# A change to a kernel

A Trainium2 kernel in Tile for eight cores. Each change is traced through the code before it is run; then its result is given, and at the end why.

## The inputs

From the reference program:

~~~python
kernel_name = 'mk_adaln_d1_jaxref_r8_e8062f'
~~~

The reference program's inputs, by name, type and shape, before any split over the cores:

~~~text
L0_attn_src: bfloat16 [4, 1024, 128]
L0_attn_ln1_g: bfloat16 [128]
L0_attn_ln1_b: bfloat16 [128]
L0_attn_ln2_g: bfloat16 [128]
L0_attn_ln2_b: bfloat16 [128]
L0_attn_W1: bfloat16 [128, 512]
L0_attn_b1: bfloat16 [512]
L0_attn_W2: bfloat16 [512, 128]
L0_attn_b2: bfloat16 [128]
L0_ffn_gate_w: bfloat16 [8, 128]
L0_ffn_w1: bfloat16 [8, 512, 128]
L0_ffn_b1: bfloat16 [8, 512]
L0_ffn_w2: bfloat16 [8, 128, 512]
L0_ffn_b2: bfloat16 [8, 128]
L0_ffn_sw1: bfloat16 [512, 128]
L0_ffn_sb1: bfloat16 [512]
L0_ffn_sw2: bfloat16 [128, 512]
L0_ffn_sb2: bfloat16 [128]
L0_c: bfloat16 [4, 128]
L0_wmod: bfloat16 [128, 768]
~~~

## The kernel

This version passes the check below.

~~~python
import numpy as np
import ml_dtypes
from concourse import bass, mybir
from concourse.libnrt import (
    PhysicalAddress,
    get_dma_mask_from_physical,
    logical_to_physical_core_id,
)
BF = mybir.dt.bfloat16
F32 = mybir.dt.float32
I32 = mybir.dt.int32
ACT = mybir.ActivationFunctionType
OP = mybir.AluOpType
AX = mybir.AxisListType
ET = mybir.EngineType
def input_shard_spec():
    return {
        "L0_attn_src": (("core_a", "core_b"), None, None),
        "L0_c": (("core_a", "core_b"), None),
    }
def _consts():
    ident = np.eye(128, dtype=np.float32)
    a = np.arange(128)[:, None]
    b = np.arange(64)[None, :]
    band = ((b <= a) & (a <= b + 64)).astype(np.float32)
    perm = np.zeros((2, 128, 128), np.float32)
    nsum = np.zeros((2, 128, 128), np.float32)
    for t in range(2):
        for gg in range(2):
            for r in range(32):
                perm[t, 32 * (2 * t + gg) + r, 64 * gg + r] = 1.0
            for i in range(4):
                head = 4 * (2 * t + gg) + i
                nsum[t, 8 * head : 8 * head + 8, 64 * gg + 32 + i] = -1.0
    mean = np.eye(128, dtype=np.float32)
    mean[127, :] = -1.0
    mean[:, 127] = 0.0
    wide = np.concatenate([ident, band, -1.0e30 * (1.0 - band), perm[0], perm[1], nsum[0], nsum[1], mean], axis=1)
    r = np.arange(128)
    cols = np.zeros((128, 12), np.float32)
    for gg in range(2):
        for i in range(4):
            q = r - 64 * gg
            cols[:, 4 * gg + i] = ((q >= 8 * i) & (q < 8 * i + 8)) | (q == 32 + i)
    q = r % 64
    cols[:, 8] = q < 32
    cols[:, 9] = (q >= 32) & (q < 36)
    cols[:, 10] = r < 127
    cols[:, 11] = r == 127
    par = np.zeros((2, 128, 10), np.float32)
    for h in range(2):
        t = 64 * np.arange(8)[None, :] + np.arange(128)[:, None]
        ok = (t >= 32) & (t < 544)
        if h == 1:
            ok |= t < 32
        else:
            ok |= t >= 544
        par[h, :, :8] = ok
        par[h, :, 8] = h
        par[h, :, 9] = 1 - h
    wide = np.concatenate([wide.astype(ml_dtypes.bfloat16), cols.view(ml_dtypes.bfloat16)], axis=1)
    return wide, par.reshape(256, 10)
def kernel(tc, ins, outs):
    nc = tc.nc
    V, S, G, T, Y = nc.vector, nc.scalar, nc.gpsimd, nc.tensor, nc.sync
    out = outs[0]
    wide_np, par_np = _consts()
    wide_d = nc.inline_tensor(wide_np, name="k_wide")
    par_d = nc.inline_tensor(par_np, name="k_par")
    x = ins["L0_attn_src"].rearrange("b s d -> (b s) d")
    pid = V.partition_id()
    hb = pid % 2
    with (
        tc.sbuf_pool(name="sb", bufs=1) as sb,
        tc.psum_pool(name="ps", bufs=1) as ps,
    ):
        BUFS = {"big": 2, "hd": 2, "o": 1, "y": 1, "tp0": 1, "tp1": 1}
        def bank(shape, tag, dt=F32):
            return ps.tile(shape, dt, name="ps_" + tag, tag=tag, bufs=BUFS[tag])
        def tp_tile(h, shape):
            return bank(shape, "tp%d" % h, BF)
        xm = sb.tile([128, 4, 128], BF, name="xm")
        xa = sb.tile([128, 8, 128], BF, name="xa")
        xh = sb.tile([64, 128], BF, name="xh")
        par2 = sb.tile([128, 2, 10], F32, name="par2")
        par = sb.tile([128, 10], F32, name="par")
        wide = sb.tile([128, 920], BF, name="wide")
        kc = sb.tile([128, 10], F32, name="kc")
        onec = sb.tile([128, 1], BF, name="onec")
        SEL = sb.tile([128, 2, 2, 128], BF, name="SEL")
        ccol = sb.tile([128, 1], BF, name="ccol")
        wmod = sb.tile([128, 768], BF, name="wmod")
        rst = sb.tile([14, 128], BF, name="rst")
        bflat = sb.tile([1, 9, 512], BF, name="bflat")
        e127 = sb.tile([1, 128], BF, name="e127")
        b2a = sb.tile([9, 128], BF, name="b2a")
        b2r = sb.tile([1, 128], BF, name="b2r")
        g2b = sb.tile([128, 2, 128], BF, name="g2b")
        W1 = sb.tile([128, 512], BF, name="W1")
        W2 = sb.tile([128, 4, 128], BF, name="W2")
        w1T = sb.tile([128, 9, 512], BF, name="w1T")
        w2T = sb.tile([128, 4, 9, 128], BF, name="w2T")
        every = sb.tile([128, 7, 2, 2, 128], BF, name="every")
        G.memset(kc[:, 0:1], float(np.exp(-1.0)))
        G.memset(kc[:, 1:2], 1e-5)
        G.memset(kc[:, 2:4], -0.5)
        for k, v in enumerate((1.0, 0.0, 1.0, 0.0, 1.44, 0.09)):
            G.memset(kc[:, 4 + k : 5 + k], v)
        G.memset(onec[:], 1.0)
        G.memset(e127[:], 0.0)
        G.memset(e127[:, 127:128], 1.0)
        G.memset(SEL[:], 0.0)
        S.preload_act_table_set("natural_log_exp_and_others")
        def row(name):
            return ins[name].rearrange("(a d) -> a d", a=1)
        Y.dma_start(out=xa[:], in_=x.rearrange("(i p) d -> p i d", p=128))
        Y.dma_start(out=xh[:], in_=x[480:544, :])
        Y.dma_start(out=par2[:], in_=par_d.rearrange("(h p) n -> p h n", h=2))
        S.dma_start(out=ccol[:], in_=ins["L0_c"].rearrange("a (p o) -> p (a o)", o=1))
        S.dma_start(out=wmod[:], in_=ins["L0_wmod"][:, :])
        S.dma_start(out=wide[:], in_=wide_d[:, :])
        def load_w1(lo, hi):
            src = ins["L0_ffn_sw1"][:, :] if lo == 8 else ins["L0_ffn_w1"][lo:hi].rearrange("e f d -> (e f) d")
            Y.dma_start_transpose(out=w1T[:, lo:hi, :].rearrange("p e f -> p (e f)").unsqueeze(1), in_=src)
        def load_w2(lo, hi):
            src = ins["L0_ffn_sw2"][:, :] if lo == 8 else ins["L0_ffn_w2"][lo:hi].rearrange("e d f -> (e d) f")
            Y.dma_start_transpose(out=w2T[:, :, lo:hi, :].rearrange("p c e d -> p c (e d)"), in_=src)
        load_w1(8, 9)
        Y.dma_start(out=bflat[:, 8, :], in_=row("L0_ffn_sb1"))
        Y.dma_start(out=bflat[:, 0:8, :], in_=ins["L0_ffn_b1"].rearrange("(a e) f -> a e f", a=1))
        load_w1(0, 2)
        load_w2(8, 9)
        Y.dma_start(out=g2b[:, 0, :], in_=ins["L0_attn_ln2_g"][:].partition_broadcast(128))
        Y.dma_start(out=g2b[:, 1, :], in_=ins["L0_attn_ln2_b"][:].partition_broadcast(128))
        Y.dma_start(out=b2a[0:8, :], in_=ins["L0_ffn_b2"][:, :])
        Y.dma_start(out=b2a[8:9, :], in_=row("L0_ffn_sb2"))
        Y.dma_start(out=b2r[:], in_=row("L0_attn_b2"))
        Y.dma_start(out=rst[0:1, :], in_=row("L0_attn_ln1_g"))
        Y.dma_start(out=rst[1:2, :], in_=row("L0_attn_ln1_b"))
        Y.dma_start(out=rst[2:10, :], in_=ins["L0_ffn_gate_w"][:, :])
        Y.dma_start(out=rst[10:14, :], in_=ins["L0_attn_b1"].rearrange("(c p) -> c p", p=128))
        Y.dma_start(out=W1[:], in_=ins["L0_attn_W1"][:, :])
        Y.dma_start(out=W2[:], in_=ins["L0_attn_W2"].rearrange("(c p) d -> p c d", p=128))
        load_w2(0, 2)
        load_w1(2, 8)
        load_w2(2, 8)
        cols = wide[:, 896:920].bitcast(F32)
        mean = wide[:, 768:896]
        ident = wide[:, 0:128]
        band = wide[:, 128:192]
        negb = wide[:, 192:256]
        perm = [wide[:, 256:384], wide[:, 384:512]]
        nsum = [wide[:, 512:640], wide[:, 640:768]]
        def rstd(out_, var):
            S.activation(out=out_, in_=var, func=ACT.Ln, bias=kc[0 : out_.shape[0], 1:2])
            S.activation(out=out_, in_=out_, func=ACT.Exp, scale=-0.5)
        def stats(mv, src, name):
            p = src.shape[0]
            st = sb.tile([128, 6], F32, name=name)
            V.bn_stats(out=st[0:p, :], in_=src)
            V.bn_aggr(out=mv, in_=st[0:p, :])
        th = sb.tile([128, 1], F32, name="th")
        sil = sb.tile([128, 3], BF, name="sil")
        mv1 = sb.tile([128, 5, 2], F32, name="mv1")
        rs1 = sb.tile([128, 5], F32, name="rs1")
        nm1 = sb.tile([128, 5], F32, name="nm1")
        st1 = sb.tile([128, 5, 6], F32, name="st1")
        xn = sb.tile([128, 4, 128], BF, name="xn")
        xnh = sb.tile([64, 128], BF, name="xnh")
        cs = sb.tile([128, 4], F32, name="cs")
        halo = sb.tile([128, 2, 2], F32, name="halo")
        lim = sb.tile([128, 2], F32, name="lim")
        okb = sb.tile([128, 2], BF, name="okb")
        oki = sb.tile([1, 1], I32, name="oki")
        hT = [sb.tile([128, 320], BF, name="hT%d" % h) for h in range(2)]
        sq = [sb.tile([128, 256], BF, name="sq%d" % h) for h in range(2)]
        rows = sb.tile([128, 2, 128], F32, name="rows")
        arow = sb.tile([128, 2, 128], F32, name="arow")
        G.tensor_tensor(out=th[:], in0=kc[:, 0:1], in1=ccol[:], op=OP.pow)
        with tc.manual_schedule(engines={ET.DVE, ET.Activation, ET.PE}):
            V.memset(mv1[:, 4, :], 1.0)
            V.tensor_copy(out=xm[:], in_=xa[:, bass.ds(hb * 4, 4), :])
            V.bn_stats(out=st1[:, 0, :], in_=xm[:, 0, :])
            V.bn_stats(out=st1[:, 1, :], in_=xm[:, 1, :])
            V.tensor_scalar(out=th[:], in0=th[:], scalar1=1.0, scalar2=None, op0=OP.add)
            V.bn_stats(out=st1[0:64, 4, :], in_=xh[:])
            V.reciprocal(out=th[:], in_=th[:])
            V.bn_stats(out=st1[:, 2, :], in_=xm[:, 2, :])
            V.tensor_tensor(out=sil[:, 0:1], in0=ccol[:], in1=th[:], op=OP.mult)
            V.tensor_tensor(out=th[:], in0=ccol[:], in1=th[:], op=OP.mult)
            V.bn_stats(out=st1[:, 3, :], in_=xm[:, 3, :])
            V.tensor_tensor(out=th[:], in0=th[:], in1=sil[:, 0:1], op=OP.subtract)
            V.bn_aggr(out=mv1[:, 0, :], in_=st1[:, 0, :])
            V.bn_aggr(out=mv1[:, 1, :], in_=st1[:, 1, :])
            V.tensor_copy(out=sil[:, 1:2], in_=th[:])
            V.bn_aggr(out=mv1[0:64, 4, :], in_=st1[0:64, 4, :])
            V.bn_aggr(out=mv1[:, 2, :], in_=st1[:, 2, :])
            V.tensor_tensor(out=sil[:, 2:3], in0=th[:], in1=sil[:, 1:2], op=OP.subtract)
            V.bn_aggr(out=mv1[:, 3, :], in_=st1[:, 3, :])
            rstd(rs1[:], mv1[:, :, 1])
            modp = bank([128, 4], "o")
            for k, src in enumerate((1, 0, 4, 3)):
                for q in range(3):
                    T.matmul(modp[:, k : k + 1], lhsT=wmod[:, 128 * src : 128 * src + 128], rhs=sil[:, q : q + 1], start=(q == 0), stop=(q == 2))
            V.tensor_copy(out=par[:], in_=par2[:, bass.ds(hb, 1), :].rearrange("p a n -> p (a n)"))
            V.scalar_tensor_tensor(out=nm1[:], in0=mv1[:, :, 0], scalar=-1.0, in1=rs1[:], op0=OP.mult, op1=OP.mult)
            V.tensor_scalar(out=xn[:, 0, :], in0=xm[:, 0, :], scalar1=mv1[:, 0, 0:1], scalar2=rs1[:, 0:1], op0=OP.subtract, op1=OP.mult)
            V.tensor_scalar(out=xn[:, 1, :], in0=xm[:, 1, :], scalar1=mv1[:, 1, 0:1], scalar2=rs1[:, 1:2], op0=OP.subtract, op1=OP.mult)
            for i in (2, 3):
                S.activation(out=xn[:, i, :], in_=xm[:, i, :], func=ACT.Identity, scale=rs1[:, i : i + 1], bias=nm1[:, i : i + 1])
            V.tensor_tensor(out=cs[:], in0=modp[:], in1=kc[:, 4:8], op=OP.add)
            V.tensor_scalar(out=xnh[:], in0=xh[:], scalar1=mv1[0:64, 4, 0:1], scalar2=rs1[0:64, 4:5], op0=OP.subtract, op1=OP.mult)
            V.tensor_tensor(out=lim[:], in0=cs[:, 0:2], in1=cs[:, 0:2], op=OP.mult)
            V.tensor_tensor(out=okb[:], in0=lim[:], in1=kc[:, 8:10], op=OP.is_le)
            Mx = sb.tile([128, 128], BF, name="Mx")
            G.tensor_scalar(out=Mx[:], in0=mean, scalar1=cs[:, 2:3], scalar2=None, op0=OP.mult)
            G.tensor_copy(out=Mx[:, 127:128], in_=cs[:, 3:4])
            for s_ in range(2):
                V.tensor_scalar(out=halo[:, s_, :], in0=cs[:, 0:2], scalar1=par[:, 8 + s_ : 9 + s_], scalar2=None, op0=OP.mult)
            okp = bank([1, 1], "y")
            tp = tp_tile(0, [128, 576])
            tph = tp[:, 512:576]
            for i in range(2):
                T.transpose(tp[:, 128 * i : 128 * i + 128], xn[:, i, :], ident)
            T.transpose(tph, xnh[:], wide[0:64, 0:64])
            T.transpose(tp[:, 256:384], xn[:, 2, :], ident)
            T.matmul(okp[:], lhsT=okb[:, 0:1], rhs=onec[:], start=True, stop=False)
            T.matmul(okp[:], lhsT=okb[:, 1:2], rhs=onec[:], start=False, stop=True)
            T.transpose(tp[:, 384:512], xn[:, 3, :], ident)
            tphs = tph[:, bass.ds(32 - hb * 32, 32)]
            V.tensor_copy(out=oki[:], in_=okp[:])
            V.tensor_scalar(out=hT[0][:, 32:320], in0=tp[:, 0:288], scalar1=cs[:, 0:1], scalar2=cs[:, 1:2], op0=OP.mult, op1=OP.add)
            V.tensor_scalar(out=hT[0][:, 0:32], in0=tphs, scalar1=halo[:, 0, 0:1], scalar2=halo[:, 0, 1:2], op0=OP.mult, op1=OP.add)
            V.tensor_tensor(out=sq[0][:], in0=hT[0][:, 32:288], in1=hT[0][:, 32:288], op=OP.mult)
            S.activation(out=sq[1][:], in_=tp[:, 256:512], func=ACT.Square, scale=cs[:, 0:1], bias=cs[:, 1:2])
            S.activation(out=hT[1][:, 0:288], in_=tp[:, 224:512], func=ACT.Identity, scale=cs[:, 0:1], bias=cs[:, 1:2])
            ops0 = [bank([128, 320], "big") for _ in range(2)]
            for t in range(2):
                T.matmul(ops0[t][:], lhsT=perm[t], rhs=hT[0][:], start=True, stop=False)
        def fold(e, tag, eng):
            wp = bank([128, 512], tag)
            T.matmul(wp[:], lhsT=Mx[:], rhs=w1T[:, e, :], start=True, stop=False)
            T.matmul(wp[:], lhsT=e127[:], rhs=bflat[:, e, :], start=False, stop=True)
            if eng is None:
                return wp
            eng(out=w1T[:, e, :], in_=wp[:])
        okr = nc.values_load(oki[0:1, 0:1], engines=[ET.PE, ET.DVE, ET.Pool], min_val=0, max_val=256)
        with tc.If(okr < 256):
            hm = sb.tile([128, 16], F32, name="hm")
            V.tensor_reduce(out=hm[:], in_=ident.rearrange("p (h d) -> p h d", d=8), axis=AX.X, op=OP.add)
            neg = sb.tile([128, 192], F32, name="neg")
            G.memset(neg[:], 0.0)
            G.affine_select(out=neg[:], in_=neg[:], pattern=[[1, 192]], compare_op=OP.is_ge, fill=-3.0e38, base=0, channel_multiplier=-1)
            G.affine_select(out=neg[:], in_=neg[:], pattern=[[-1, 192]], compare_op=OP.is_ge, fill=-3.0e38, base=64, channel_multiplier=1)
            for h in range(2):
                for i in range(2):
                    mx = sb.tile([128, 16], F32, name="mx", tag="mx", bufs=2)
                    for hd in range(16):
                        hq = sb.tile([128, 128], BF, name="hq", tag="hq", bufs=2)
                        V.tensor_scalar(out=hq[:], in0=hT[h][:, 32 + 128 * i : 160 + 128 * i], scalar1=hm[:, hd : hd + 1], scalar2=None, op0=OP.mult)
                        sc = bank([128, 192], "hd")
                        T.matmul(sc[:], lhsT=hq[:], rhs=hT[h][:, 128 * i : 128 * i + 192], start=True, stop=True)
                        sm = sb.tile([128, 192], F32, name="sm", tag="sm", bufs=2)
                        V.tensor_tensor(out=sm[:], in0=sc[:], in1=neg[:], op=OP.add)
                        V.tensor_reduce(out=mx[:, hd : hd + 1], in_=sm[:], axis=AX.X, op=OP.max)
                    mf = sb.tile([128, 16, 8], BF, name="mf", tag="mf", bufs=2)
                    V.memset(mf[:], 0.0)
                    V.tensor_copy(out=mf[:, :, 0], in_=mx[:])
                    mt = tp_tile(1, [128, 128])
                    T.transpose(mt[:], mf[:].rearrange("p h d -> p (h d)"), ident)
                    V.tensor_copy(out=sq[h][:, 128 * i : 128 * i + 128], in_=mt[:])
        mv2 = [sb.tile([128, 2, 2], F32, name="mv2%d" % h) for h in range(2)]
        KA = [sb.tile([128, 2, 320], BF, name="KA%d" % h) for h in range(2)]
        QR = [sb.tile([128, 2, 256], BF, name="QR%d" % h) for h in range(2)]
        QX = [sb.tile([128, 2, 8, 256], BF, name="QX%d" % h) for h in range(2)]
        VW = [sb.tile([128, 4, 16, 9], BF, name="VW%d" % h) for h in range(2)]
        def keys(h, t, src):
            S.activation(out=KA[h][:, t, :], in_=src[:], func=ACT.Identity, scale=cols[:, 8:9], bias=cols[:, 9:10])
        def expand(h, i):
            if h == 0 and i == 7:
                S.activation(out=QX[h][:, :, i, :], in_=QR[h][:], func=ACT.Identity, scale=cols[:, i : i + 1])
            else:
                V.tensor_scalar(out=QX[h][:, :, i, :], in0=QR[h][:], scalar1=cols[:, i : i + 1], scalar2=None, op0=OP.mult)
        def values_t(h):
            tpv = tp_tile(1 - h, [128, 4, 128])
            for j in range(4):
                T.transpose(tpv[:, j, :], hT[h][:, 64 * j : 64 * j + 128], ident)
            return tpv
        def values(h, tpv):
            V.tensor_copy(out=VW[h][:, :, :, 0:8], in_=tpv[:].rearrange("p j (h d) -> p j h d", d=8))
            G.tensor_copy(out=VW[h][:, :, :, 8], in_=par[:, 4 * h : 4 * h + 4].unsqueeze(2).to_broadcast([128, 4, 16]))
        def score(h, u):
            j, t = divmod(u, 2)
            big = bank([128, 8, 64], "big")
            pe_mask = h == 0 or t == 0
            T.matmul(big[:], lhsT=KA[h][:, t, 64 * j : 64 * j + 128], rhs=QX[h][:, t, :, 64 * j : 64 * j + 64], start=True, stop=not pe_mask)
            P2 = sb.tile([128, 8, 64], BF, name="P2", tag="P2", bufs=6)
            if pe_mask:
                T.matmul(big[:], lhsT=ident, rhs=negb.unsqueeze(1).to_broadcast([128, 8, 64]), start=False, stop=True)
                S.activation(out=P2[:], in_=big[:], func=ACT.Exp)
            else:
                P = sb.tile([128, 8, 64], BF, name="P", tag="P", bufs=3)
                S.activation(out=P[:], in_=big[:], func=ACT.Exp)
                V.tensor_tensor(out=P2[:], in0=P[:], in1=band.unsqueeze(1).to_broadcast([128, 8, 64]), op=OP.mult)
            return P2
        def weigh(h, u, P2, oT):
            j, t = divmod(u, 2)
            for i in range(4):
                pr = 4 * t + i
                T.matmul(
                    oT[:, j % 2, pr, :],
                    lhsT=P2[:, 2 * i : 2 * i + 2, :].rearrange("p a q -> p (a q)"),
                    rhs=VW[h][:, j, 2 * pr : 2 * pr + 2, :].rearrange("p a d -> p (a d)"),
                    start=True, stop=True,
                )
        def normalise(h, ti, oT):
            rden = sb.tile([128, 2, 8, 2], F32, name="rden%d%d" % (h, ti))
            att = sb.tile([128, 2, 8, 2, 8], BF, name="att%d%d" % (h, ti))
            o5 = oT[:].rearrange("p w a (b d) -> p w a b d", d=9)
            V.reciprocal(out=rden[:], in_=o5[:, :, :, :, 8])
            for w in range(2):
                V.tensor_tensor(out=att[:, w], in0=o5[:, w, :, :, 0:8], in1=rden[:, w].unsqueeze(3).to_broadcast([128, 8, 2, 8]), op=OP.mult)
            return att
        def merge(h, ti, att, y1):
            T.matmul(y1[:, ti, :], lhsT=hT[h][:, 32 + 128 * ti : 160 + 128 * ti], rhs=ident, start=True, stop=False)
            for hp in range(2):
                dst = y1[:, ti, :].rearrange("p (a b d) -> p a b d", b=2, d=8)[:, :, hp, :]
                for w in range(2):
                    T.matmul(dst, lhsT=SEL[:, w, hp, :], rhs=att[:, w, :, hp, :], start=False, stop=(w == 1 and hp == 1))
            stats(mv2[h][:, ti, :], y1[:, ti, :], "st2%d%d" % (h, ti))
        def rstd2(out_, mv, name):
            if name.endswith("0"):
                return rstd(out_, mv[:, :, 1])
            ve = sb.tile([128, 2], F32, name=name)
            G.tensor_scalar(out=ve[:], in0=mv[:, :, 1], scalar1=1e-5, scalar2=None, op0=OP.add)
            G.tensor_tensor(out=out_, in0=ve[:], in1=kc[:, 2:4], op=OP.pow)
        acc = [sb.tile([128, 2, 128], F32, name="acc%d" % h) for h in range(2)]
        xT = [sb.tile([128, 256], BF, name="xT%d" % h) for h in range(2)]
        h4T = [sb.tile([128, 256], BF, name="h4T%d" % h) for h in range(2)]
        def chain(h, y1):
            rs2 = sb.tile([128, 2], F32, name="rs2%d" % h)
            rstd2(rs2[:], mv2[h], "ve2%d" % h)
            xn2 = sb.tile([128, 2, 128], BF, name="xn2%d" % h)
            tp2 = tp_tile(h, [128, 2, 128])
            for i in range(2):
                V.tensor_scalar(out=xn2[:, i, :], in0=y1[:, i, :], scalar1=mv2[h][:, i, 0:1], scalar2=rs2[:, i : i + 1], op0=OP.subtract, op1=OP.mult)
                T.transpose(tp2[:, i, :], xn2[:, i, :], ident)
            x1T = sb.tile([128, 256], BF, name="x1T%d" % h)
            V.tensor_scalar(out=x1T[:], in0=tp2[:].rearrange("p i n -> p (i n)"), scalar1=RT[:, 0:1], scalar2=RT[:, 1:2], op0=OP.mult, op1=OP.add)
            f1 = sb.tile([128, 4, 256], BF, name="f1%d" % h)
            for c2 in range(2):
                big = bank([128, 2, 256], "big" if h else "hd")
                for u in range(2):
                    c = 2 * c2 + u
                    T.matmul(big[:, u, :], lhsT=W1[:, 128 * c : 128 * c + 128], rhs=x1T[:], start=True, stop=True)
                    if u:
                        S.activation(out=f1[:, c, :], in_=big[:, u, :], func=ACT.Relu, bias=BT[:, c : c + 1])
                    else:
                        V.tensor_scalar(out=f1[:, c, :], in0=big[:, u, :], scalar1=BT[:, c : c + 1], scalar2=0.0, op0=OP.add, op1=OP.max)
            y2 = bank([128, 2, 128], "big" if h else "y")
            mv3 = sb.tile([128, 2, 2], F32, name="mv3%d" % h)
            rs3 = sb.tile([128, 2], F32, name="rs3%d" % h)
            for i in range(2):
                T.matmul(y2[:, i, :], lhsT=ones[:], rhs=b2r[:], start=True, stop=False)
                T.matmul(y2[:, i, :], lhsT=x1T[:, 128 * i : 128 * i + 128], rhs=ident, start=False, stop=False)
                for c in range(4):
                    T.matmul(y2[:, i, :], lhsT=f1[:, c, 128 * i : 128 * i + 128], rhs=W2[:, c, :], start=False, stop=(c == 3))
                stats(mv3[:, i, :], y2[:, i, :], "st3%d%d" % (h, i))
            rstd2(rs3[:], mv3, "ve3%d" % h)
            yn = sb.tile([128, 2, 128], F32, name="yn%d" % h)
            mv4 = sb.tile([128, 2, 2], F32, name="mv4%d" % h)
            rs4 = sb.tile([128, 2], F32, name="rs4%d" % h)
            for i in range(2):
                V.scalar_tensor_tensor(out=yn[:, i, :], in0=y2[:, i, :], scalar=mv3[:, i, 0:1], in1=Grow[:], op0=OP.subtract, op1=OP.mult)
            for i in range(2):
                V.scalar_tensor_tensor(out=acc[h][:, i, :], in0=yn[:, i, :], scalar=rs3[:, i : i + 1], in1=xB[:, 2 * h + i, :], op0=OP.mult, op1=OP.add)
                stats(mv4[:, i, :], acc[h][:, i, :], "st4%d%d" % (h, i))
            rstd2(rs4[:], mv4, "ve4%d" % h)
            if h == 0:
                dum = sb.tile([128, 2], F32, name="dum")
                S.activation(out=dum[:], in_=rs4[:], func=ACT.Gelu)
            xn4 = sb.tile([128, 2, 128], BF, name="xn4%d" % h)
            tp4 = tp_tile(h, [128, 2, 128])
            for i in range(2):
                V.tensor_scalar(out=xn4[:, i, :], in0=acc[h][:, i, :], scalar1=mv4[:, i, 0:1], scalar2=rs4[:, i : i + 1], op0=OP.subtract, op1=OP.mult)
                T.transpose(tp4[:, i, :], xn4[:, i, :], ident)
            V.tensor_scalar(out=xT[h][:], in0=tp4[:].rearrange("p i n -> p (i n)"), scalar1=cols[:, 10:11], scalar2=cols[:, 11:12], op0=OP.mult, op1=OP.add)
            V.tensor_scalar(out=h4T[h][:], in0=tp4[:].rearrange("p i n -> p (i n)"), scalar1=cs[:, 2:3], scalar2=cs[:, 3:4], op0=OP.mult, op1=OP.add)
        def gate(h):
            gp = bank([128, 2, 8], "tp%d" % h)
            for i in range(2):
                T.matmul(gp[:, i, :], lhsT=h4T[h][:, 128 * i : 128 * i + 128], rhs=gwT[:], start=True, stop=True)
            lg = sb.tile([128, 2, 8], F32, name="lg%d" % h)
            m8 = sb.tile([128, 2, 8], F32, name="m8%d" % h)
            ex = sb.tile([128, 2, 8], F32, name="ex%d" % h)
            en = sb.tile([128, 2, 8], F32, name="en%d" % h)
            den = sb.tile([128, 2], F32, name="den%d" % h)
            lr = sb.tile([128, 2, 8], F32, name="lr%d" % h)
            we = sb.tile([128, 2, 9], F32, name="we%d" % h)
            web = sb.tile([128, 2, 9], BF, name="web%d" % h)
            weT = sb.tile([9, 2, 128], BF, name="weT%d" % h)
            V.tensor_copy(out=lg[:], in_=gp[:])
            for i in range(2):
                V.max(out=m8[:, i, :], in_=lg[:, i, :])
            V.tensor_tensor(out=ex[:], in0=lg[:], in1=m8[:, :, 0:1].to_broadcast([128, 2, 8]), op=OP.subtract)
            S.activation(out=ex[:], in_=ex[:], func=ACT.Tanh, scale=0.5)
            V.tensor_scalar(out=en[:], in0=ex[:], scalar1=-1.0, scalar2=1.0, op0=OP.mult, op1=OP.add)
            V.reciprocal(out=en[:], in_=en[:])
            V.scalar_tensor_tensor(out=ex[:], in0=ex[:], scalar=1.0, in1=en[:], op0=OP.add, op1=OP.mult)
            V.tensor_reduce(out=den[:], in_=ex[:], axis=AX.X, op=OP.add)
            V.reciprocal(out=den[:], in_=den[:])
            V.tensor_tensor(out=ex[:], in0=ex[:], in1=den[:].unsqueeze(2).to_broadcast([128, 2, 8]), op=OP.mult)
            V.memset(m8[:, :, 2:8], 3.0e38)
            for i in range(2):
                V.match_replace(out=lr[:, i, :], in_to_replace=m8[:, i, :], in_values=lg[:, i, :], imm_value=-3.0e38)
            V.tensor_tensor(out=lr[:], in0=lr[:], in1=lg[:], op=OP.not_equal)
            V.memset(we[:, :, 8:9], 1.0)
            V.tensor_tensor(out=we[:, :, 0:8], in0=ex[:], in1=lr[:], op=OP.mult)
            V.tensor_copy(out=web[:], in_=we[:])
            tpw = tp_tile(h, [9, 2, 128])
            for i in range(2):
                T.transpose(tpw[:, i, :], web[:, i, :], ident)
            V.tensor_copy(out=weT[:], in_=tpw[:])
            return we, weT
        ycount = [0]
        hcount = [0]
        def ytag():
            ycount[0] += 1
            return ("y", "o")[ycount[0] % 2]
        def htag(h):
            hcount[0] += h
            return ("hd", "big")[(hcount[0] // 2) % 2]
        def hidden(h, e, hid):
            for c2 in range(2):
                hd = bank([128, 2, 256], htag(h))
                for u in range(2):
                    c = 2 * c2 + u
                    T.matmul(hd[:, u, :], lhsT=w1T[:, e, 128 * c : 128 * c + 128], rhs=xT[h][:], start=True, stop=True)
                S.activation(out=hid[:, 2 * c2 : 2 * c2 + 2, :], in_=hd[:], func=ACT.Gelu)
        def project(h, e, hid, we, weT):
            yp = bank([128, 2, 128], ytag())
            for i in range(2):
                for c in range(4):
                    T.matmul(yp[:, i, :], lhsT=hid[:, c, 128 * i : 128 * i + 128], rhs=w2T[:, c, e, :], start=(c == 0), stop=(c == 3 and e != 8))
                if e == 8:
                    T.matmul(yp[:, i, :], lhsT=weT[:, i, :], rhs=b2a[:], start=False, stop=True)
            if e == 8:
                V.tensor_tensor(out=acc[h][:], in0=yp[:], in1=acc[h][:], op=OP.add)
            else:
                for i in range(2):
                    V.scalar_tensor_tensor(out=acc[h][:, i, :], in0=yp[:, i, :], scalar=we[:, i, e : e + 1], in1=acc[h][:, i, :], op0=OP.mult, op1=OP.add)
        def y1_tile():
            return bank([128, 2, 128], "hd")
        with tc.manual_schedule(engines={ET.DVE, ET.Activation, ET.PE}):
            for t in range(2):
                T.matmul(ops0[t][:, 32:288], lhsT=nsum[t], rhs=sq[0][:], start=False, stop=True)
            for t in range(2):
                S.copy(out=QR[0][:, t, :], in_=ops0[t][:, 32:288])
            tpvA = values_t(0)
            rowp = bank([128, 2, 128], "y")
            for k, src in enumerate((2, 5)):
                for q in range(3):
                    T.matmul(rowp[:, k, :], lhsT=sil[:, q : q + 1].to_broadcast([128, 128]), rhs=wmod[:, 128 * src : 128 * src + 128], start=(q == 0), stop=(q == 2))
            for t in range(2):
                keys(0, t, ops0[t])
            for i in range(8):
                expand(0, i)
            S.copy(out=rows[:], in_=rowp[:])
            S.activation(out=arow[:], in_=rowp[:], func=ACT.Abs)
            g1 = sb.tile([128, 2, 128], F32, name="g1")
            gbr = sb.tile([128, 128], BF, name="gbr")
            G.tensor_scalar(out=arow[:], in0=arow[:], scalar1=0.25, scalar2=None, op0=OP.max)
            G.tensor_scalar(out=g1[:], in0=rows[:], scalar1=0.0, scalar2=2.0, op0=OP.is_ge, op1=OP.mult)
            G.tensor_scalar(out=g1[:], in0=g1[:], scalar1=-1.0, scalar2=None, op0=OP.add)
            G.tensor_tensor(out=g1[:], in0=g1[:], in1=arow[:], op=OP.mult)
            G.tensor_copy(out=gbr[:], in_=g1[:, 1, :])
            for w in range(2):
                for hp in range(2):
                    G.tensor_copy(out=SEL[64 * hp : 64 * hp + 64, w, hp, 64 * w : 64 * w + 64], in_=wide[64 * hp : 64 * hp + 64, 64 * hp : 64 * hp + 64])
            Grow = sb.tile([128, 128], BF, name="Grow")
            Brow = sb.tile([128, 128], F32, name="Brow")
            G.tensor_tensor(out=Grow[:], in0=g1[:, 0, :], in1=g2b[:, 0, :], op=OP.mult)
            G.tensor_tensor(out=Brow[:], in0=g1[:, 0, :], in1=g2b[:, 1, :], op=OP.mult)
            xB = sb.tile([128, 4, 128], F32, name="xB")
            G.tensor_tensor(out=xB[:], in0=xm[:], in1=Brow[:].unsqueeze(1).to_broadcast([128, 4, 128]), op=OP.add)
            G.tensor_tensor(out=b2a[:], in0=b2a[:], in1=g1[0:9, 1, :], op=OP.mult)
            ones = sb.tile([1, 128], BF, name="ones")
            G.memset(ones[:], 1.0)
            order = [0, 8, 1, 2, 3, 4, 5, 6, 7]
            for e in (8, 0, 1, 2, 3, 4, 5, 6, 7):
                G.tensor_tensor(out=w2T[:, :, e, :], in0=w2T[:, :, e, :], in1=gbr[:].unsqueeze(1).to_broadcast([128, 4, 128]), op=OP.mult)
            values(0, tpvA)
            w8 = fold(8, "hd", None)
            w0 = fold(0, "hd", None)
            p = {}
            p[0] = score(0, 0)
            V.tensor_copy(out=w1T[:, 8, :], in_=w8[:])
            V.tensor_copy(out=w1T[:, 0, :], in_=w0[:])
            V.tensor_scalar(out=hT[1][:, 288:320], in0=tphs, scalar1=halo[:, 1, 0:1], scalar2=halo[:, 1, 1:2], op0=OP.mult, op1=OP.add)
            p[1] = score(0, 1)
            ops1 = []
            for t in range(2):
                ops1.append(bank([128, 320], "hd"))
                T.matmul(ops1[t][:], lhsT=perm[t], rhs=hT[1][:], start=True, stop=False)
                T.matmul(ops1[t][:, 32:288], lhsT=nsum[t], rhs=sq[1][:], start=False, stop=True)
                V.tensor_copy(out=QR[1][:, t, :], in_=ops1[t][:, 32:288])
            p[2] = score(0, 2)
            oT0 = bank([128, 2, 8, 18], "o")
            weigh(0, 0, p[0], oT0)
            keys(1, 0, ops1[0])
            p[3] = score(0, 3)
            weigh(0, 1, p[1], oT0)
            for i in range(4):
                expand(1, i)
            p[4] = score(0, 4)
            weigh(0, 2, p[2], oT0)
            tpvB = values_t(1)
            keys(1, 1, ops1[1])
            p[5] = score(0, 5)
            weigh(0, 3, p[3], oT0)
            att0 = normalise(0, 0, oT0)
            p[6] = score(0, 6)
            oT1 = bank([128, 2, 8, 18], "y")
            weigh(0, 4, p[4], oT1)
            for i in range(4, 8):
                expand(1, i)
            p[7] = score(0, 7)
            weigh(0, 5, p[5], oT1)
            y1A = y1_tile()
            merge(0, 0, att0, y1A)
            weigh(0, 6, p[6], oT1)
            weigh(0, 7, p[7], oT1)
            att1 = normalise(0, 1, oT1)
            merge(0, 1, att1, y1A)
            values(1, tpvB)
            tpb = tp_tile(1, [128, 14])
            T.transpose(tpb[:], rst[:], wide[0:14, 0:14])
            RT = sb.tile([128, 2], F32, name="RT")
            BT = sb.tile([128, 4], F32, name="BT")
            gwT = sb.tile([128, 8], BF, name="gwT")
            V.tensor_copy(out=RT[:], in_=tpb[:, 0:2])
            V.tensor_copy(out=gwT[:], in_=tpb[:, 2:10])
            V.tensor_copy(out=BT[:], in_=tpb[:, 10:14])
        for e in (1, 2):
            fold(e, "tp1", V.tensor_copy)
        chain(0, y1A)
        y1B = y1_tile()
        for ti in range(2):
            oT = bank([128, 2, 8, 18], "o")
            for u in range(4 * ti, 4 * ti + 4):
                weigh(1, u, score(1, u), oT)
            merge(1, ti, normalise(1, ti, oT), y1B)
        gA = gate(0)
        for e in (3, 4, 5, 6, 7):
            fold(e, "tp0", V.tensor_copy)
        chain(1, y1B)
        gB = gate(1)
        fin = [sb.tile([128, 2, 128], BF, name="fin%d" % h) for h in range(2)]
        work = [(h, e) for h in range(2) for e in order]
        prev = None
        for h, e in work + [(None, None)]:
            if h is not None:
                hid = sb.tile([128, 4, 256], BF, name="hid", tag="hid", bufs=3)
                hidden(h, e, hid)
            if prev is not None:
                ph, pe, phid = prev
                project(ph, pe, phid, *(gA, gB)[ph])
                if pe == order[-1]:
                    V.tensor_copy(out=fin[ph][:], in_=acc[ph][:])
            prev = (h, e, hid) if h is not None else None
        def dest(r, h):
            return out.rearrange("b (r h i p) d -> p (b r) h i d", r=2, h=2, p=128)[:, r, h, :, :]
        G.tensor_copy(out=every[0:1, 0, 0, 0, 0:2], in_=h4T[0][0:1, 0:2])
        with tc.collective(replica_groups=[list(range(8))], shared_outs=[every[:]], sems=2) as cc:
            for arm in tc.SwitchCoreId([ET.Pool, ET.SP], n=256):
                rank = arm.logical % 8
                par_ = arm.node_id_4 & 1
                base = arm.logical - rank
                phys = [logical_to_physical_core_id(base + r, par_, trn_type="TRN2") for r in range(8)]
                masks = [get_dma_mask_from_physical(phys[r], phys[0]) for r in range(8)]
                root = PhysicalAddress.from_phys(phys[0], node_id=arm.node_id_4)
                if rank == 0:
                    cc.wait_entry_barrier(synchronizes=[every[:]])
                for h in range(2):
                    if rank:
                        cc.remote_dma(
                            every[:, rank - 1, h, :, :], fin[h][:], remote_sem=cc.sems[h],
                            pid=root.pnc, routing_id=root.rid, dma_engine_mask=masks[rank],
                        )
                    else:
                        inc = sum(bin(m).count("1") for m in masks[1:])
                        cc.wait_inc(cc.sems[h], inc, acquire=[every[:]])
                        Y.dma_start(out=dest(0, h), in_=fin[h][:])
                        for r in range(1, 8):
                            Y.dma_start(out=dest(r, h), in_=every[:, r - 1, h, :, :])
~~~

## The check

Each version is built for the chip and then run in the instruction-level simulator with its race detector on. The run must end, and the outputs must be finite and agree with the reference within bounds. A version can fail by a data race, a semaphore race, a deadlock, NaN or inf, wrong values, a read of memory that it has not written, or a refusal by the build. The simulator fills memory that was never written with NaN and refuses most reads of bytes that still belong to an earlier tile. Tile gives a tile its slot at its first write; tiles of one tag take their slots in the order in which the code first writes them, while other ready work may be reordered; a deadlock over slots is found when the kernel is built. The race detector takes semaphore waits and drains, with what follows from them, as order. Queue order serves between TensorE's matmuls and transposes, except in the row-tile case below; on another engine it does not order a compute instruction's write after an earlier compute instruction's read, whatever the distance. It also counts as data races, when nothing orders them, two engines on one PSUM bank and 32-partition quadrant, reads included; two matmuls from different row tiles of one tiling mode into one bank and quadrant; and two Pool instructions in which different Q7 cores both read or both write the same 16 partitions, the cores being counted from each operand's start partition. A wait on an engine's compute instruction covers its earlier compute instructions. Most reads of SBUF or PSUM bytes last written under another tensor's name are refused, padding included.

## Change 1, to the kernel above

~~~diff
--- before.py
+++ after.py
@@ -92,6 +92,8 @@
         wmod = sb.tile([128, 768], BF, name="wmod")
         rst = sb.tile([14, 128], BF, name="rst")
         bflat = sb.tile([1, 9, 512], BF, name="bflat")
+        bz = sb.tile([128, 2, 512], BF, name="bz")
+        zero = sb.tile([128, 512], BF, name="zero")
         e127 = sb.tile([1, 128], BF, name="e127")
         b2a = sb.tile([9, 128], BF, name="b2a")
         b2r = sb.tile([1, 128], BF, name="b2r")
@@ -107,6 +109,7 @@
         for k, v in enumerate((1.0, 0.0, 1.0, 0.0, 1.44, 0.09)):
             G.memset(kc[:, 4 + k : 5 + k], v)
         G.memset(onec[:], 1.0)
+        G.memset(zero[:], 0.0)
         G.memset(e127[:], 0.0)
         G.memset(e127[:, 127:128], 1.0)
         G.memset(SEL[:], 0.0)
@@ -126,10 +129,9 @@
             src = ins["L0_ffn_sw2"][:, :] if lo == 8 else ins["L0_ffn_w2"][lo:hi].rearrange("e d f -> (e d) f")
             Y.dma_start_transpose(out=w2T[:, :, lo:hi, :].rearrange("p c e d -> p c (e d)"), in_=src)
         load_w1(8, 9)
-        Y.dma_start(out=bflat[:, 8, :], in_=row("L0_ffn_sb1"))
-        Y.dma_start(out=bflat[:, 0:8, :], in_=ins["L0_ffn_b1"].rearrange("(a e) f -> a e f", a=1))
         load_w1(0, 2)
         load_w2(8, 9)
+        Y.dma_start(out=bflat[:, 1:8, :], in_=ins["L0_ffn_b1"][1:8, :].rearrange("(a e) f -> a e f", a=1))
         Y.dma_start(out=g2b[:, 0, :], in_=ins["L0_attn_ln2_g"][:].partition_broadcast(128))
         Y.dma_start(out=g2b[:, 1, :], in_=ins["L0_attn_ln2_b"][:].partition_broadcast(128))
         Y.dma_start(out=b2a[0:8, :], in_=ins["L0_ffn_b2"][:, :])
@@ -177,6 +179,13 @@
         rows = sb.tile([128, 2, 128], F32, name="rows")
         arow = sb.tile([128, 2, 128], F32, name="arow")
         G.tensor_tensor(out=th[:], in0=kc[:, 0:1], in1=ccol[:], op=OP.pow)
+        def warm(n, w=512):
+            wp = bank([128, 512], "hd")
+            for _ in range(n):
+                T.matmul(wp[:, 0:w], lhsT=zero[:, 0:128], rhs=zero[:, 0:w], start=True, stop=True)
+        V.memset(bz[:], 0.0)
+        Y.dma_start(out=bz[127:128, 0, :], in_=row("L0_ffn_sb1"))
+        Y.dma_start(out=bz[127:128, 1, :], in_=ins["L0_ffn_b1"][0:1, :])
         with tc.manual_schedule(engines={ET.DVE, ET.Activation, ET.PE}):
             V.memset(mv1[:, 4, :], 1.0)
             V.tensor_copy(out=xm[:], in_=xa[:, bass.ds(hb * 4, 4), :])
@@ -227,6 +236,7 @@
             T.matmul(okp[:], lhsT=okb[:, 0:1], rhs=onec[:], start=True, stop=False)
             T.matmul(okp[:], lhsT=okb[:, 1:2], rhs=onec[:], start=False, stop=True)
             T.transpose(tp[:, 384:512], xn[:, 3, :], ident)
+            warm(2)
             tphs = tph[:, bass.ds(32 - hb * 32, 32)]
             V.tensor_copy(out=oki[:], in_=okp[:])
             V.tensor_scalar(out=hT[0][:, 32:320], in0=tp[:, 0:288], scalar1=cs[:, 0:1], scalar2=cs[:, 1:2], op0=OP.mult, op1=OP.add)
@@ -237,10 +247,12 @@
             ops0 = [bank([128, 320], "big") for _ in range(2)]
             for t in range(2):
                 T.matmul(ops0[t][:], lhsT=perm[t], rhs=hT[0][:], start=True, stop=False)
+            warm(1, 256)
         def fold(e, tag, eng):
             wp = bank([128, 512], tag)
-            T.matmul(wp[:], lhsT=Mx[:], rhs=w1T[:, e, :], start=True, stop=False)
-            T.matmul(wp[:], lhsT=e127[:], rhs=bflat[:, e, :], start=False, stop=True)
+            T.matmul(wp[:], lhsT=Mx[:], rhs=w1T[:, e, :], start=True, stop=eng is None)
+            if eng:
+                T.matmul(wp[:], lhsT=e127[:], rhs=bflat[:, e, :], start=False, stop=True)
             if eng is None:
                 return wp
             eng(out=w1T[:, e, :], in_=wp[:])
@@ -291,7 +303,7 @@
             G.tensor_copy(out=VW[h][:, :, :, 8], in_=par[:, 4 * h : 4 * h + 4].unsqueeze(2).to_broadcast([128, 4, 16]))
         def score(h, u):
             j, t = divmod(u, 2)
-            big = bank([128, 8, 64], "big")
+            big = bank([128, 8, 64], "hd" if (u in (3, 5, 7) if h == 0 else u % 3 == 2) else "big")
             pe_mask = h == 0 or t == 0
             T.matmul(big[:], lhsT=KA[h][:, t, 64 * j : 64 * j + 128], rhs=QX[h][:, t, :, 64 * j : 64 * j + 64], start=True, stop=not pe_mask)
             P2 = sb.tile([128, 8, 64], BF, name="P2", tag="P2", bufs=6)
@@ -349,7 +361,7 @@
             V.tensor_scalar(out=x1T[:], in0=tp2[:].rearrange("p i n -> p (i n)"), scalar1=RT[:, 0:1], scalar2=RT[:, 1:2], op0=OP.mult, op1=OP.add)
             f1 = sb.tile([128, 4, 256], BF, name="f1%d" % h)
             for c2 in range(2):
-                big = bank([128, 2, 256], "big" if h else "hd")
+                big = bank([128, 2, 256], "big" if h else ("y", "tp1")[c2])
                 for u in range(2):
                     c = 2 * c2 + u
                     T.matmul(big[:, u, :], lhsT=W1[:, 128 * c : 128 * c + 128], rhs=x1T[:], start=True, stop=True)
@@ -494,8 +506,8 @@
             w0 = fold(0, "hd", None)
             p = {}
             p[0] = score(0, 0)
-            V.tensor_copy(out=w1T[:, 8, :], in_=w8[:])
-            V.tensor_copy(out=w1T[:, 0, :], in_=w0[:])
+            V.tensor_tensor(out=w1T[:, 8, :], in0=w8[:], in1=bz[:, 0, :], op=OP.add)
+            V.tensor_tensor(out=w1T[:, 0, :], in0=w0[:], in1=bz[:, 1, :], op=OP.add)
             V.tensor_scalar(out=hT[1][:, 288:320], in0=tphs, scalar1=halo[:, 1, 0:1], scalar2=halo[:, 1, 1:2], op0=OP.mult, op1=OP.add)
             p[1] = score(0, 1)
             ops1 = []
@@ -541,8 +553,6 @@
             V.tensor_copy(out=RT[:], in_=tpb[:, 0:2])
             V.tensor_copy(out=gwT[:], in_=tpb[:, 2:10])
             V.tensor_copy(out=BT[:], in_=tpb[:, 10:14])
-        for e in (1, 2):
-            fold(e, "tp1", V.tensor_copy)
         chain(0, y1A)
         y1B = y1_tile()
         for ti in range(2):
@@ -550,9 +560,9 @@
             for u in range(4 * ti, 4 * ti + 4):
                 weigh(1, u, score(1, u), oT)
             merge(1, ti, normalise(1, ti, oT), y1B)
+        for e in range(1, 8):
+            fold(e, "hd", S.copy if e % 2 else V.tensor_copy)
         gA = gate(0)
-        for e in (3, 4, 5, 6, 7):
-            fold(e, "tp0", V.tensor_copy)
         chain(1, y1B)
         gB = gate(1)
         fin = [sb.tile([128, 2, 128], BF, name="fin%d" % h) for h in range(2)]
~~~

### Trace

1. The hunks, in order.
- New tiles: `bz` (bf16, 2 KiB per partition) and `zero` (bf16, 1 KiB).
- `G.memset(zero[:], 0.0)` is added.
- The `bflat` loads shrink to rows 1..7 and move after `load_w2(8, 9)`.
- `warm` is added (tag `hd`), along with `V.memset(bz[:], 0.0)` and two DMAs into partition 127 of `bz`.
- `warm(2)` follows the fifth transpose, and `warm(1, 256)` follows the `perm` matmuls.
- `fold` drops its bias matmul when `eng is None`.
- `score` uses `hd` for h=0, u=3,5,7 and for h=1, u=2,5.
- `chain(0)` puts its W1 results in tags `y` and `tp1`.
- `w8` and `w0` are copied out by an add with `bz`.
- Folds 1..7 move after the h=1 attention, all on `hd`, evacuated alternately by ScalarE and VectorE.

2. Space. PSUM keeps 2+2+1+1+1+1 = 8 banks, since no tag was added. SBUF grows by 3 KiB. The large tiles (`QX` at 8 KiB each, `w1T`, `w2T` and `bflat` at 9 KiB each, `every` at 7 KiB) leave the sum far from 208 KiB. No space fault.

3. Is every `bflat` row that is read also written? The load fills `bflat[:, 1:8, :]` from `[1:8, :]`, shape [1, 7, 512] on both sides. The only reader is `rhs=bflat[:, e, :]` under `if eng:`. The calls with an engine are e=1..7, and e=8 and 0 pass None. Rows 0 and 8 are unwritten and unread.

4. Is `bz` whole before it is read? `V.memset(bz[:], 0.0)` covers 128 partitions and both slots. The DMAs then write [1, 512] at partition 127 under the same name, from sources of shape [1, 512]. They need no cast, because the earlier plain loads of these inputs also went to bf16 tiles through the SP queue. The memset-to-DMA and DMA-to-add orders are tracked dependencies that Tile gives semaphores. The DMAs sit late in the SP queue, behind the weight loads. None of those loads waits on work that follows the adds, so the wait ends.

5. Is the arithmetic the same? The old second matmul had `e127` with its only 1 at column 127, so it added the bias to output row 127 alone. Now `w8[:]` plus `bz[:, 0, :]` adds the sb1 row at partition 127 and zero elsewhere. Slot 1 holds `L0_ffn_b1` row 0, matching `w0`. The sum is still formed in fp32 and rounded once to bf16. The operands are one PSUM input and one SBUF input, both starting at partition 0, which is legal: the Trainium skill's PSUM page allows VectorE at most one PSUM tensor input. With None, `stop=eng is None` is True, so each group is one complete matmul.

6. The warm matmuls. `zero[:, 0:128]` and `zero[:, 0:w]` are fully written by GpSimd, and the TensorE read waits on that by semaphore. Outputs are [128, 512] and [128, 256] fp32, at most one bank. Nothing reads `wp`, so its release depends only on TensorE matmuls. Two warm tiles fill the two `hd` slots and are then free. The next `hd` tile, whether `sc` in the `If` or `w8`, is again first written by TensorE with start=True. TensorE order is enough here, and that start clears the written-bits and overwrites.

7. The `hd` order in the second manual block: w8, w0, ops1[0], ops1[1], p3, p5, p7, y1A.
- ops1[0] needs w8 released by the add on VectorE, which stands earlier in code. ops1[1] needs w0 likewise.
- Can p3 hang on ops1? ops1[0] is read by the `QR[1]` copy and by `keys(1, 0, ops1[0])`, both before `p[3] = score(0, 3)`. Its slot is free.
- p5 comes after `keys(1, 1, ops1[1])`, which releases the other slot. The Exp of p3 is also issued inside its own `score` call.
- p7 and then y1A find slots released by earlier Exps.

Every wait points to an earlier line of the in-order engines.

8. The `big` order: ops0[0], ops0[1], p0, p1, p2, p4, p6. Both ops0 tiles are read by `S.copy` and by `keys(0, t, ...)` before p0. Each later score needs only an earlier Exp.

9. `chain(0)`: can `y` or `tp1` hang? The `y` order is okp, rowp, oT1, c2=0 result, y2.
- oT1 is released by `att1`, before the chain.
- y2 needs the c2=0 result released by its two f1 writes, and neither needs y2.
- For `tp1`, `tpb` is released by the RT, gwT and BT copies, then the c2=1 result takes the bank. The next `tp1` tile is in `chain(1)`.

In one bank, VectorE reads u=0 while ScalarE reads u=1. Both are accesses to the same tile's bank, which Tile's bank tracking serialises, so there is no collision.

10. The `hd` order after the block: y1A, score(1,2), y1B, score(1,5), folds 1..7, then hidden.
- While y1A lives, score(1,2) takes the other slot and its Exp frees it.
- y1B is first written in `merge(1, 0, ...)`, after score(1,3), so while y1A lives it takes that slot. Calling `y1_tile()` earlier holds nothing.
- Does score(1,5) then find both slots held? y1A is held until `xn2` in `chain(0)`, y1B until `chain(1)`. Up to `xn2`, `chain(0)` needs `mv2[0]`, ScalarE and `tp0`, and no `hd` tile at all now. So y1A is released and score(1,5) proceeds.

Had f1 kept `hd`, the c2 results would have shared this tag with y1A; they no longer do.

11. The folds run with y1B still live. Each takes the other slot, is evacuated, and releases it, seven times in turn. None waits on `chain(1)`, which later frees y1B. Hidden then has both slots. In `fold(e, "hd", S.copy if e % 2 else V.tensor_copy)`, both accept out and in_, and fp32 PSUM to bf16 SBUF is legal on ScalarE and VectorE. Copy sits in every activation set, by the Trainium skill's ScalarE page. `w1T[:, e, :]` is read by the fold's matmul before it is overwritten, and hidden reads it afterwards; these are tracked dependencies.

12. Row tiles: the K=1 `e127` matmul follows the K=128 one in a fold's bank, a different tiling mode. Between successive folds a VectorE or ScalarE read and the slot release intervene. The same holds for the K=1 y2 matmul after the c2=0 result in `y`.

13. Weighing: the riskiest new access is score(1,5) taking `hd` while y1B is live. It is closed by `big = bank([128, 2, 256], "big" if h else ("y", "tp1")[c2])`, which lets `chain(0)` finish with y1A without an `hd` slot. No race, unwritten read or value change was found, so the forecast is a pass.

Verdict before the run: it passes the check (chance of passing: 88 in 100).

### Result

The version passed the check.

## Why change 1 passed

A near version deadlocked:

~~~text
concourse.bass_interp.DeadlockException: Deadlock detected!
Tile ps_hd_865 (needed by I-866, InstMatmult from kernel.py::308) is waiting for a slot of tag 'hd' of pool 'ps' (bufs=2); all of that tag's slots are held by ps_hd_857, ps_hd_861.
If the tiles on a line above must be live at the same time, raise bufs= for their tag or give some of them another tag.
Core 0, ins I-868, InstMatmult from kernel.py::311 deadlocked waiting for instruction I-866, InstMatmult from kernel.py::308 to start in instruction I-868
Core 0, ins I-869, InstActivation from kernel.py::312 deadlocked waiting for instruction I-868, InstMatmult from kernel.py::311 to complete in instruction I-869
[cut]
~~~

From that version to this one:

~~~diff
--- before.py
+++ after.py
@@ -304,5 +304,5 @@
         def score(h, u):
             j, t = divmod(u, 2)
-            big = bank([128, 8, 64], "hd" if u % 3 == 2 else "big")
+            big = bank([128, 8, 64], "hd" if (u in (3, 5, 7) if h == 0 else u % 3 == 2) else "big")
             pe_mask = h == 0 or t == 0
             T.matmul(big[:], lhsT=KA[h][:, t, 64 * j : 64 * j + 128], rhs=QX[h][:, t, :, 64 * j : 64 * j + 64], start=True, stop=not pe_mask)
~~~

The tight place is tag `hd`, with two slots, in the second manual block. `ops1[0]` and `ops1[1]` hold both once w8 and w0 are copied out. The `QR[1]` copies read them, but their last readers are `keys(1, 0, ops1[0])`, after p2, and `keys(1, 1, ops1[1])`, after p4.

The deciding rule comes from the code and the message. A score that takes `hd` must stand after the last reader of the tile whose slot it needs when that reader is on ScalarE, as `keys` is, because the order of ScalarE and TensorE is fixed inside `tc.manual_schedule`.

The near version's `"hd" if u % 3 == 2 else "big"` put p2 on `hd`. The message says tile ps_hd_865, needed by matmul I-866, finds both slots held by ps_hd_857 and ps_hd_861. Those are very likely the two `ops1` tiles: counting one number per tile and instruction gives 857, 861 and 865. I-868, the mask matmul, waits for I-866, and I-869, the Exp, waits for I-868. The freeing `keys(1, 0, ops1[0])` stands behind that Exp on ScalarE, so the slot never came free.

The condition `u in (3, 5, 7) if h == 0` leaves p2 on `big`. p3 follows the first `keys` and p5 the second, so each finds a free slot.

On a chip. No chip run of this version is shown, and a pass in the simulator leaves that open.

The trace in hindsight. The forecast was right. Step 7 decided it: it listed the `hd` order and placed both `keys` calls before p3 and p5, the order the near version broke at p2. Step 13 is false where it says score(1,5) "is closed by" the f1 tag line. y1A's last reader is the `xn2` computation, ahead of the f1 matmuls, so its slot frees whichever tag f1 takes; step 10 had this right. The pass settles, at the build, the slot doubts of steps 7 to 11 and, for the simulator, the fill of `bz`. No step rested on a left-out line.

To carry over. When a tile is moved to another PSUM tag inside a `tc.manual_schedule` block, list that tag's tiles by first write and check that the last reader of the tile whose slot is needed stands before the new tile's first write, on every engine in between.
